# A change to a kernel

A Trainium2 kernel in raw Bass. Each change is traced through the code before it is run; then its result is given, and at the end why.

## The inputs

The reference program's inputs, by name, type and shape:

~~~text
L0_attn_emb: float32 [8, 256, 128]
L0_attn_W1: float32 [128, 128]
L0_attn_W2: float32 [128, 128]
L0_attn_W3: float32 [128, 128]
L0_attn_Wo: float32 [128, 128]
L0_ffn_Wqkv: float32 [6, 128, 3072]
L0_ffn_q_scale: float32 [6, 64]
L0_ffn_k_scale: float32 [6, 64]
L0_ffn_Wo: float32 [6, 1024, 128]
L0_ffn_ln_g: float32 [6, 128]
L0_ffn_ln_b: float32 [6, 128]
L0_ffn_W1: float32 [6, 128, 682]
L0_ffn_b1: float32 [6, 682]
L0_ffn_W2: float32 [6, 341, 128]
L0_ffn_b2: float32 [6, 128]
L0_c: float32 [8, 128]
L0_wmod: float32 [128, 768]
~~~

## The kernel

This version passes the check below. Parts that the changes do not touch are left out, as marked.

~~~python
from contextlib import ExitStack
import concourse.bass as bass
from concourse import mybir
ACT = mybir.ActivationFunctionType
ALU = mybir.AluOpType
AX = mybir.AxisListType
F32 = mybir.dt.float32
BF16 = mybir.dt.bfloat16
F32R = mybir.dt.float32r
P = 128
B, N, E = 8, 256, 128
T = B * N
DEPTH = 6
AH, AD = 8, 16
# ... lines 15 to 17 left out
H, D = 16, 64
INNER = H * D
W = 32
SPAN = 64
U = N // P
HC = H // 2
VD = D + 1
ON = 66
VW = (H // 2) * (D + 1) + 8
HID = 341
HT = [(0, 128), (128, 128), (256, HID - 256)]
SLOTS = DEPTH * B
# ... lines 30 to 34 left out
CREDIT = 8
C_ID, C_MEAN, C_SUM2, C_MASK = 0, 128, 256, 384
C_ROPE = C_MASK + 2 * SPAN
# ... lines 38 to 40 left out
def build(nc, xT, w1s, w2s, w3T, woT, cT, wmod, wqkv, scales, wo, params, w1, w2, consts, out):
    with ExitStack() as ctx:
# ... lines 43 to 48 left out
        mean_w = cst[:, C_MEAN:C_MEAN + P]
# ... lines 50 to 69 left out
        v_sb = sb("v_sb", [P, U, 4, VW])
# ... lines 71 to 75 left out
        rnorm = sb("rnorm", [P, 2 * H])
        rmax = sb("rmax", [P, H])
        rden = sb("rden", [P, H])
# ... lines 79 to 82 left out
        f_y, f_r = f_a1[:, 1, 0:N], f_a1[:, 1, N:2 * N]
        f_sq = f_a2[:, 0:N]
# ... lines 85 to 89 left out
        def take(at, *shape):
            n = 1
            for s in shape:
                n *= s
            assert at + n <= 14 * 1024
            v = arena[:, at:at + n]
            if len(shape) == 2:
                v = v.rearrange("p (a b) -> p a b", a=shape[0])
            elif len(shape) == 3:
                v = v.rearrange("p (a b c) -> p a b c", a=shape[0], b=shape[1])
            return v
        t_cos = take(0, U, 2, INNER)
        t_sin = take(4096, 2, INNER)
        sq = take(6144, 2, INNER)
# ... lines 104 to 110 stand in the diff
        ln_r = take(6144, NC, CH)
        a_h = take(0, T)
        a_q = take(2048, AG, T // 4)
        a_k = take(6144, AG, T // 4)
        a_w1 = take(11264, AG, 2 * AD)
        a_w2 = take(11520, AG, 2 * AD)
        a_w3 = take(11776, E)
        a_wo = take(11904, E)
        a_cT = take(12032, B)
# ... lines 120 to 134 left out
        ps = ctx.enter_context(nc.psum_tensor("ps", [P, 8, 512], F32))
        def pair_of_banks(g):
            return ps[:, 2 * g:2 * g + 2, :]
# ... lines 138 to 144 left out
        a_turned a_pt_ready a_pv a_o_copied a_o_turned a_recip a_o_ready a_out_mm x1_ready h0_ready
        f_shifted f_mean f_centred f_squared f_var f_log f_rstd f_normed f_scaled
        f_high f_split w1_high w1_ready
# ... lines 148 to 155 stand in the diff
            for c in range(NC):
                ready(pe, c)
                pe.matmul(ps[:, c, :], mean_w, src[:, c, :], start=True, stop=True).then_inc(s["ln_mean"], 1)
            for c in range(NC):
                pe.wait_ge(s["ln_squared"], NC * k + c + 1)
                pe.matmul(ps[:, 4 + c, :], mean_w, ln_sq[:, c, :], start=True, stop=True).then_inc(s["ln_var"], 1)
# ... lines 162 to 171 left out
        def ln_scalar(act, k):
# ... lines 173 to 175 left out
            for c in range(NC):
                act.wait_ge(s["ln_var"], NC * k + c + 1)
                act.activation(ln_r[:, c, :], ps[:, 4 + c, :], ACT.Ln, bias=1e-5).then_inc(s["ln_log"], 1)
                act.wait_ge(s["ln_log"], NC * k + c + 1)
                act.activation(ln_r[:, c, :], ln_r[:, c, :], ACT.Exp, scale=-0.5).then_inc(s["ln_rstd"], 1)
        x1_c = x1[:, :].rearrange("p (c t) -> p c t", c=NC)
        credited = """
        f_shifted f_mean f_centred f_squared f_var f_log f_rstd f_normed f_scaled
        f_high f_split w1_high w1_ready
# ... lines 185 to 192 stand in the diff
            return f >> 3
        def of_sequence(h, f, late=0):
            return h[:, bass.ds((f & (B - 1)) * HP + (1 - late), N)]
        def snap(engine, value):
            return value if isinstance(value, int) else engine.snap(value)
        block = ctx.enter_context(nc.Block())
        @block.sync
        def _(sp):
# ... lines 201 to 214 left out
            def load_out(layer):
                sp.wait_ge(s["projected"], CREDIT + B * layer)
# ... lines 217 to 234 left out
            def move_v(pair, m):
# ... lines 236 to 238 left out
                sp.wait_ge(s["v_moved"], moved)
                sp.wait_ge(s["attended"], CREDIT + 2 * n - 2)
                for w in range(4):
                    for c in range(2):
                        lo, hi = max(W * (w - 1), 0), W * (w + 1)
                        sp.dma_start(v_sb[D * c + SPAN - (hi - lo):D * c + SPAN, m, w, 0:H // 2 * VD],
                                     v_nat[lo:hi, c, :, :].rearrange("p h d -> p (h d)"))\
                          .then_inc(s["v_moved"], 16)
            def carry_v(pair):
                moved, done = CREDIT + 16 * (18 * pair + 8), CREDIT + 4 * pair
                sp.wait_ge(s["v_moved"], moved)
                sp.wait_ge(s["attended"], done)
                for c in range(2):
                    sp.dma_start(v_sb[D * c:D * c + W, 1, 0, 0:H // 2 * VD],
                                 v_sb[D * c + W:D * c + SPAN, 0, 3, 0:H // 2 * VD]).then_inc(s["v_moved"], 16)
# ... lines 254 to 278 left out
            for c in range(NC):
                sp.wait_ge(s["final_done"], 2 * c + 2)
                sp.dma_start(out[:, CH * c:CH * c + CH], x1[:, CH * c:CH * c + CH]).then_inc(s["stored"], 16)
            sp.wait_ge(s["stored"], 16 * NC)
        @block.gpsimd
        def _(pool):
            pool.memset(v_sb[:, :, :, :], 1.0).then_inc(s["a_zeroed"], 1)
# ... lines 286 to 299 left out
                pool.wait_ge(s["x_split"], CREDIT + 2 * n + 2)
            def rotate(pair, m, j):
                n = 2 * pair + m
# ... lines 303 to 316 stand in the diff
                                   cst[:, C_ROPE + 4 * D * m:C_ROPE + 4 * D * (m + 1)]
                                   .rearrange("p (k d) -> p k d", k=4), scl[:, :, :], ALU.mult)\
                    .then_inc(s["rope_odd" if m else "rope_even"], B)
            def split_weights(layer, j):
                pool.wait_ge(s["w_high"], CREDIT + 3 * layer + j + 1)
                w = slice(INNER * j, INNER * j + INNER)
# ... lines 323 to 328 left out
            def divide(f):
                pool.wait_ge(s["f_rstd"], CREDIT + f + 1)
                pool.wait_ge(s["f_centred"], CREDIT + f + 1)
                pool.wait_ge(s["f_split"], CREDIT + f)
                pool.tensor_tensor(f_y, f_c, f_r, ALU.mult).then_inc(s["f_normed"], 1)
            def scale_norm(f):
                pool.wait_ge(s["f_normed"], CREDIT + f + 1)
                pool.wait_ge(s["p_n_loaded"], 16 * layer_of(f) + 16)
                pool.sem_inc(s["pool_waited"], 1)
                pool.tensor_scalar(f_y, f_y, par[:, L_G:L_G + 1], par[:, L_B:L_B + 1],
                                   ALU.mult, ALU.add).then_inc(s["f_scaled"], 1)
            def rest(f):
                pool.wait_ge(s["f_high"], CREDIT + f + 1)
                pool.tensor_tensor(f_lo[:, :], f_y, f_hi[:, :].bitcast(F32), ALU.subtract).then_inc(s["f_split"], 1)
            def slot(g, norm=True, ahead=True, more=True, after=None, layer=None):
# ... lines 344 to 350 stand in the diff
                        split_weights(layer, 2)
                    low(g + 1, 1)
                if norm:
                    scale_norm(f)
                if ahead:
# ... lines 356 to 362 stand in the diff
                    if after == 6:
                        split_weights(layer, 1)
                    if more:
# ... lines 366 to 368 left out
                if ahead:
# ... lines 370 to 378 left out
            pool.wait_ge(s["a_v_staged"], 2 * AH)
            pool.memset(v_sb[:, :, :, :], 1.0).then_inc(s["zeroed"], 1)
            low(0, 0)
# ... lines 382 to 388 stand in the diff
            slot(0, norm=False)
            slot(1, norm=False)
            slot(2, after=2, layer=0)
            with pool.Fori(0, DEPTH - 1) as layer:
# ... lines 393 to 409 left out
        def _(pe):
            pe.wait_ge(s["mod_loaded"], 32)
            pe.wait_ge(s["silu_ready"], 1)
            for k in range(6):
                mm = pe.matmul(ps[:, 7, B * k:B * k + B], a_wm[:, E * k:E * k + E], a_sil, start=True, stop=True)
            mm.then_inc(s["mod_mm"], 1)
# ... lines 416 to 422 left out
            for u in range(T // P):
                mm = pe.matmul(ps[:, 4 + u // 4, P * (u % 4):][:, 0:P], a_h[:, P * u:P * u + P], a_w3,
                               start=True, stop=True)
            mm.then_inc(s["a_v_mm"], 1)
            for n, w in enumerate((a_w1, a_w2)):
                for g in range(AG):
# ... lines 429 to 431 left out
                    for j in range(4):
                        mm = pe.matmul(ps[32 * j:32 * j + 32, i % 4, :], w[:, g, :],
                                       a_h[:, CH * j:CH * j + CH], start=True, stop=True)
                    mm.then_inc(s["a_proj"], 1)
# ... lines 436 to 445 left out
            def a_scores(i, k, half):
                pe.wait_ge(s["a_staged"], 2 * i + 2)
                pe.wait_ge(s["a_exped"], CREDIT + 8 * i - 4 + 4 * half)
                for q in range(4):
                    j, c = 2 * half + q % 2, q // 2
                    mm = pe.matmul(ps[:, j, N * c:N * c + N], a_qs[32 * j:32 * j + 32, k, c, :],
                                   a_ks[32 * j:32 * j + 32, k, :], start=True, stop=True,
                                   tile_position=(32 * j, 0))
                mm.then_inc(s["a_scored"], 1)
            def a_turn(i, half):
                pe.wait_ge(s["a_exped"], CREDIT + 8 * i + 4 * half + 4)
                pe.wait_ge(s["a_pt_ready"], CREDIT + 2 * i + half)
                for q in range(4):
                    for kh in range(2):
                        mm = pe.transpose(ps[:, 4 + q // 2, P * (2 * (q % 2) + kh):][:, 0:P],
                                          a_p[:, 4 * half + q, P * kh:P * kh + P], ident)
                mm.then_inc(s["a_turned"], 1)
            def a_attend(i, k):
# ... lines 464 to 467 left out
                for c in range(2):
                    for kh in range(2):
                        for j in range(4):
                            mm = pe.matmul(ps[32 * j:32 * j + 32, 6, P * c:P * c + P], a_vs[:, k, j, kh, :],
                                           a_pt[:, 2 * j + c, kh, :], start=(kh == 0), stop=(kh == 1),
                                           tile_position=(0, 32 * j), skip_group_check=True)
                mm.then_inc(s["a_pv"], 1)
            def a_turn_o(i):
                pe.wait_ge(s["a_o_copied"], i + 1)
                pe.wait_ge(s["a_o_ready"], CREDIT + i)
                for c in range(2):
                    mm = pe.transpose(ps[:, 7, P * c:P * c + P], a_of[:, c, :], ident)
# ... lines 480 to 501 left out
            for b in range(B):
                for c in range(2):
                    mm = pe.matmul(ps[:, b // 2, N * (b % 2) + P * c:][:, 0:P],
                                   a_o[:, b // 2, c, b % 2, :, :].rearrange("p h d -> p (h d)"), a_wo,
                                   start=True, stop=True)
                if b % 2:
                    mm.then_inc(s["a_out_mm"], 1)
# ... lines 509 to 511 left out
            def q(pair, m):
                n = 2 * pair + m
                pe.wait_ge(s["x_split"], CREDIT + 2 * n + 2)
                pe.wait_ge(s["o_copied"], CREDIT + n - 2)
# ... lines 516 to 530 left out
            def project_in(m, j, bank):
# ... lines 532 to 534 left out
                for c in range(2):
                    w = slice(INNER * j + 512 * c, INNER * j + 512 * c + 512)
                    pe.matmul(ps[:, bank + c, :], x_hi[:, m, :], wqkv_lo[:, w], start=False, stop=False)
                    mm = pe.matmul(ps[:, bank + c, :], x_hi[:, m, :], wqkv_hi[:, w], start=False, stop=True)
                return mm
            def turn(bank, c, src):
                width = src.shape[1]
                for t in range(2):
                    r = slice(64 * t, 64 * t + 64)
                    mm = pe.transpose(ps[0:width, bank + t, 64 * c:64 * c + 64], src[r], ident[r, r],
                                      tile_position=(64 * t, 0))
                return mm
            def turn_k(pair, m):
                n = 2 * pair + m
                pe.wait_ge(s["k_scaled"], CREDIT + n + 1)
                if m:
                    pe.wait_ge(s["att_done"], CREDIT + pair)
# ... lines 552 to 558 stand in the diff
                mm.then_inc(s["k_turned"], 1)
# ... lines 560 to 566 stand in the diff
                mm.then_inc(s["q_turned"], 1)
            def scores(pair, m, g):
                n = 2 * pair + m
                if g == 0:
                    pe.wait_ge(s["q_copied"], CREDIT + n + 1)
                    pe.wait_ge(s["k_copied"], CREDIT + n + 1)
                    pe.sem_inc(s["pe_waited"], 1)
# ... lines 574 to 580 left out
                for hh in range(4):
                    for w in range(4):
                        for c in range(2):
                            r = slice(D * c, D * c + D)
                            mm = pe.matmul(ps[W * w:W * w + W, 4 * g + c, SPAN * hh:SPAN * hh + SPAN],
                                           q_t[r, 4 * g + hh, W * w:W * w + W],
                                           k_t[r, 4 * g + hh, P * m + W * w:P * m + W * w + SPAN],
                                           start=False, stop=(hh == 3), skip_group_check=True,
                                           tile_position=(D * c, W * w))
                mm.then_inc(s["scored"], 1)
# ... lines 591 to 628 stand in the diff
                pe.wait_ge(s["centred"], CREDIT + 4 * pair + 5 if not isinstance(pair, int) or pair < SLOTS - 1
                           else CREDIT + 4 * pair + 4)
                for c in range(H // 2):
                    mm = pe.matmul(ps[:, 0, 0:N], wo_sb[:, c, :], o_t[:, c, :], start=(c == 0),
                                   stop=(c == H // 2 - 1), skip_group_check=True)
# ... lines 634 to 645 stand in the diff
                pe.matmul(out, w1_hi[:, k, w], f_lo[:, :], start=False, stop=False, skip_group_check=True)
                return pe.matmul(out, w1_hi[:, k, w], f_hi[:, :], start=False, stop=True, skip_group_check=True)
            def gates_up(f):
                pe.wait_ge(s["f_split"], CREDIT + f + 1)
                pe.wait_ge(s["w1_ready"], CREDIT + f + 1)
                g = f + LAG if not isinstance(f, int) else min(f + LAG, SLOTS - 1)
                pe.wait_ge(s["v_copied"], CREDIT + 2 * g + 2)
                up(ps[:, 7, 0:N], 1, 2).then_inc(s["f_gate_up"], 1)
                pe.wait_ge(s["centred"], CREDIT + 4 * g + 1)
                up(ps[:, 1, 0:N], 1, 0)
                up(ps[:, 1, N:2 * N], 1, 1).then_inc(s["f_gate_up"], 1)
            def values_up(f):
# ... lines 658 to 660 left out
                pe.wait_ge(s["att_done"], CREDIT + (f + LAG if not isinstance(f, int) else min(f + LAG, SLOTS)))
                up(ps[:, 0, 0:N], 0, 2).then_inc(s["f_value_up"], 1)
            def down(f):
                pe.wait_ge(s["f_prod"], CREDIT + 3 * f + 3)
                pe.wait_ge(s["w_2_loaded"], 32 * layer_of(f) + 32)
                for i in range(3):
                    size = HT[i][1]
                    mm = pe.matmul(ps[:, 0, 0:N], w2_sb[0:size, i, :], f_a[0:size, i, :],
                                   start=(i == 0), stop=(i == 2))
                mm.then_inc(s["f_down"], 1)
            def slot(g, out=True, ff=True, ahead=True):
                scores(g, 0, 0)
                scores(g, 0, 1)
                if ahead:
# ... lines 675 to 678 left out
                    project_out(g - 1)
                if ahead:
                    k(g + 1, 0, gates=ff)
# ... lines 682 to 719 stand in the diff
                values_up(f)
                down(f)
            pe.wait_ge(s["zeroed"], 6)
# ... lines 723 to 735 left out
            slot(2, ff=False)
            with pe.Fori(LAG, SLOTS - 1) as g:
                slot(pe.snap(g))
# ... lines 739 to 745 stand in the diff
                last_down(f)
        @block.scalar
        def _(act):
            act.preload_act_table_set("natural_log_exp_and_others")
            act.wait_ge(s["mod_loaded"], 32)
            act.activation(a_sil, a_cT, ACT.Exp, scale=-1.0).then_inc(s["silu_e"], 1)
            act.wait_ge(s["mod_mm"], 1)
            act.activation(mod[:, :, :].rearrange("p k b -> p (k b)"), ps[:, 7, 0:6 * B], ACT.Copy)\
               .then_inc(s["mod_ready"], 1)
            ln_scalar(act, 0)
            def round_weights(layer, j):
# ... lines 757 to 759 left out
                act.activation(wqkv_hi[:, w], wqkv_sb[:, w], ACT.Copy).then_inc(s["w_high"], 1)
# ... lines 761 to 769 left out
            for a in range(4):
                for r in range(4):
                    act.activation(a_v[32 * r:32 * r + 32, :, :, :, 0:AD]
# ... lines 773 to 775 left out
                                   ACT.Copy).then_inc(s["a_v_ready"], 1)
            for g in range(AG):
                act.wait_ge(s["a_summed"], g + 1)
                act.activation(a_k[:, g, :], ps[:, 4 + g % 2, :], ACT.Copy).then_inc(s["a_k_ready"], 1)
            def a_exps(i, half):
                act.wait_ge(s["a_negated"], 2 * i + half + 1)
                act.wait_ge(s["a_turned"], CREDIT + 2 * i - 1 + half)
                for q in range(4):
                    k = 4 * half + q
                    act.activation(a_p[:, k, :], ps[:, 2 * half + q // 2, N * (q % 2):][:, 0:N], ACT.Exp,
                                   bias=a_nmax[:, k:k + 1], scale=AH ** -0.5).then_inc(s["a_exped"], 1)
# ... lines 787 to 814 left out
            def high(pair, m):
# ... lines 816 to 819 left out
                act.activation(x_hi[0:64, m, :], h0[0:64, bass.ds(col + 1, P)], ACT.Copy).then_inc(s["x_high"], 1)
                act.activation(x_hi[64:128, m, :], h0[64:128, bass.ds(col, P)], ACT.Copy).then_inc(s["x_high"], 1)
            def square_of(pair, m, j):
                n = 2 * pair + m
                act.wait_ge(s["roped"], CREDIT + 4 * n + 2 * j + 2)
                act.wait_ge(s["normed"], CREDIT + 2 * n)
                act.activation(sq[:, j, :], pair_of_banks((1, 3)[j]).rearrange("p a b -> p (a b)"),
                               ACT.Square).then_inc(s["squared"], 1)
            def inverse_norms(pair, m):
                n = 2 * pair + m
                act.wait_ge(s["guarded"], CREDIT + n + 1)
                act.activation(norml[:, :], norm2[:, :], ACT.Ln, scale=2.0 ** 24).then_inc(s["logged"], 1)
                act.wait_ge(s["logged"], CREDIT + n + 1)
                act.wait_ge(s["q_scaled"], CREDIT + n)
                act.wait_ge(s["k_scaled"], CREDIT + n)
                act.activation(rnorm[:, :], norml[:, :], ACT.Exp, scale=-0.5, bias=8.317766166719343)\
                   .then_inc(s["inverted"], 1)
            def copy_q(pair, m):
                n = 2 * pair + m
                act.wait_ge(s["q_turned"], CREDIT + n + 1)
                act.wait_ge(s["scored"], CREDIT + 2 * n)
# ... lines 841 to 843 left out
            def copy_k(pair, m):
                n = 2 * pair + m
                act.wait_ge(s["k_turned"], CREDIT + n + 1)
                act.wait_ge(s["scored"], CREDIT + 2 * n)
                src = pair_of_banks(0).rearrange("p t (c k) -> p t c k", c=8)
                act.activation(k_t[:, :, W + P * m:W + P * m + P].rearrange("p c (t k) -> p t c k", t=2), src,
                               ACT.Copy).then_inc(s["k_copied"], 1)
            def copy_v(pair, m):
                act.wait_ge(s["v_proj"], CREDIT + 2 * pair + m + 1)
                act.wait_ge(s["v_moved"], CREDIT + 16 * (18 * pair + 8 * m))
                act.activation(v_nat[:, :, :, 0:D].rearrange("p c h d -> p h c d"),
                               pair_of_banks(3).rearrange("p a (h c d) -> p (a h) c d", h=4, c=2),
                               ACT.Copy).then_inc(s["v_copied"], 1)
            def exps(pair, m, g):
                n = 2 * pair + m
                act.wait_ge(s["centred"], CREDIT + 2 * n + g + 1)
                v = s_sb[:, g, :, :].rearrange("p h k -> p (h k)")
                act.activation(v, v, ACT.Exp).then_inc(s["exped"], 1)
            def copy_p(pair, m):
                n = 2 * pair + m
                act.wait_ge(s["p_turned"], CREDIT + n + 1)
                act.wait_ge(s["attended"], CREDIT + 2 * n)
                act.activation(p_t.rearrange("p c (t k) -> p t c k", t=2),
                               pair_of_banks(2).rearrange("p t (c k) -> p t c k", c=8), ACT.Copy)\
# ... lines 868 to 877 stand in the diff
                act.wait_ge(s["f_centred"], CREDIT + f)
                act.activation(f_x[0:64], of_sequence(h1, f)[0:64], ACT.Copy).then_inc(s["f_shifted"], 1)
                act.activation(f_x[64:128], of_sequence(h1, f, 1)[64:128], ACT.Copy).then_inc(s["f_shifted"], 1)
            def square(f):
                act.wait_ge(s["f_centred"], CREDIT + f + 1)
                act.wait_ge(s["f_var"], CREDIT + f)
                act.activation(f_sq, f_c, ACT.Square).then_inc(s["f_squared"], 1)
# ... lines 885 to 891 stand in the diff
                act.wait_ge(s["f_scaled"], CREDIT + f + 1)
                act.wait_ge(s["f_value_up"], CREDIT + 2 * f)
                act.activation(f_hi[:, :], f_y, ACT.Copy).then_inc(s["f_high"], 1)
            def gates(f):
# ... lines 896 to 898 left out
                for i in (2, 0, 1):
                    size = HT[i][1]
                    if i != 1:
                        act.wait_ge(s["f_gate_up"], CREDIT + 2 * f + (1 if i == 2 else 2))
                    act.activation(f_g[0:size, i, :], ps[0:size, 7 if i == 2 else 1, N * (i % 2):][:, 0:N], ACT.Gelu,
# ... lines 904 to 915 stand in the diff
                if ahead:
                    square_of(g + 1, 0, 0)
                    square_of(g + 1, 0, 1)
# ... lines 919 to 923 left out
                if ahead:
                    copy_v(g + 1, 0)
                    inverse_norms(g + 1, 0)
                exps(g, 1, 0)
                if norm:
                    round_norm(g - 2)
                if after == 6:
                    round_weights(layer, 0)
# ... lines 932 to 952 stand in the diff
                    copy_v(g + 1, 1)
                    inverse_norms(g + 1, 1)
# ... lines 955 to 959 left out
            square_of(0, 0, 0)
            square_of(0, 0, 1)
# ... lines 962 to 995 left out
        def _(dve):
            for name in credited:
                dve.sem_inc(s[name], CREDIT)
            dve.wait_ge(s["silu_e"], 1)
            dve.tensor_scalar(a_sil, a_sil, 1.0, None, ALU.add).then_inc(s["silu_1"], 1)
            dve.wait_ge(s["silu_1"], 1)
            dve.reciprocal(a_sil, a_sil).then_inc(s["silu_r"], 1)
            dve.wait_ge(s["silu_r"], 1)
            dve.tensor_tensor(a_sil, a_sil, a_cT, ALU.mult).then_inc(s["silu_ready"], 1)
# ... lines 1005 to 1102 left out
            def modulate(b):
                dve.wait_ge(s["ln_normed"], NC + b // 2 + 1)
                dve.tensor_scalar(h0[:, HP * b + 1:HP * b + HP], xc[:, N * b:N * b + N], mod[:, 4, b:b + 1],
                                  mod[:, 3, b:b + 1], ALU.mult, ALU.add).then_inc(s["h0_ready"], 1)
            def rope_products(pair, m, j):
# ... lines 1108 to 1111 left out
                dve.wait_ge(s["rope_added"], CREDIT + 2 * n - 1 + j)
                src = pair_of_banks((1, 3)[j])
                tc, ts = rope[:, m, 2 * j, :], rope[:, m, 2 * j + 1, :]
                dve.tensor_tensor(t_cos[:, m, j, :].rearrange("p (h d) -> p h d", h=H),
                                  src.rearrange("p a (h d) -> p (a h) d", h=8),
                                  tc.unsqueeze(1).to_broadcast([P, H, D]), ALU.mult).then_inc(s["roped"], 1)
                dve.tensor_tensor(t_sin[:, j, :].rearrange("p (h s d) -> p h s d", h=H, s=2),
                                  src.rearrange("p a (h s d) -> p (a h) s d", h=8, s=2)[:, :, ::-1, :],
                                  ts.rearrange("p (s d) -> p s d", s=2).unsqueeze(1)
                                  .to_broadcast([P, H, 2, D // 2]), ALU.mult).then_inc(s["roped"], 1)
            def norms(pair, m):
                n = 2 * pair + m
                for j in range(2):
                    dve.wait_ge(s["squared"], CREDIT + 2 * n + 1 + j)
                    dve.wait_ge(s["logged"], CREDIT + n)
                    dve.tensor_reduce(norm2[:, H * j:H * j + H], sq[:, j, :].rearrange("p (h d) -> p h d", h=H),
                                      AX.X, ALU.add).then_inc(s["normed"], 1)
                dve.wait_ge(s["normed"], CREDIT + 2 * n + 2)
                dve.tensor_scalar(norm2[:, :], norm2[:, :], 1e-24, None, ALU.max).then_inc(s["guarded"], 1)
            def centre(pair, m, g):
                n = 2 * pair + m
                dve.wait_ge(s["scored"], CREDIT + 2 * n + g + 1)
                src = pair_of_banks(2 * g)[:, :, 0:4 * SPAN].rearrange("p a (h k) -> p a h k", h=4)
                mx = rmax[:, HC * g:HC * g + HC].rearrange("p (h a) -> p a h", a=2)
                dve.tensor_reduce(mx, src, AX.X, ALU.max)\
                   .then_inc(s["maxed"], 1)
                dve.wait_ge(s["maxed"], CREDIT + 2 * n + g + 1)
# ... lines 1139 to 1156 stand in the diff
                   .then_inc(s["att_done"], 1)
            def subtract_mean(f):
                dve.wait_ge(s["f_mean"], CREDIT + f + 1)
                dve.wait_ge(s["f_normed"], CREDIT + f)
                dve.wait_ge(s["f_squared"], CREDIT + f)
                dve.tensor_tensor(f_c, f_x, ps[:, 1, 0:N], ALU.subtract).then_inc(s["f_centred"], 1)
            def products(f):
                dve.wait_ge(s["f_down"], CREDIT + f)
                dve.wait_ge(s["p_h_loaded"], 16 * layer_of(f) + 16)
                for i in range(3):
# ... lines 1167 to 1171 left out
                    dve.scalar_tensor_tensor(f_a[0:size, i, :], ps[0:size, 0 if i == 2 else 1, N * (i % 2):][:, 0:N],
                                             par[0:size, L_BA + i:L_BA + i + 1], f_g[0:size, i, :],
                                             ALU.add, ALU.mult).then_inc(s["f_prod"], 1)
            def add(f):
                dve.wait_ge(s["f_down"], CREDIT + f + 1)
                dve.wait_ge(s["p_o_loaded"], 16 * layer_of(f) + 16)
                dve.scalar_tensor_tensor(of_sequence(h0, f), ps[:, 0, 0:N], par[:, L_B2:L_B2 + 1],
                                         of_sequence(h1, f), ALU.add, ALU.add).then_inc(s["f_done"], 1)
# ... lines 1180 to 1185 stand in the diff
                if out:
# ... lines 1187 to 1207 stand in the diff
                dve.wait_ge(s["f_done"], CREDIT + SLOTS - B + b + 1)
                dve.scalar_tensor_tensor(x1[:, N * b:N * b + N], h0[:, HP * b + 1:HP * b + HP], gate[:, 1, b:b + 1],
                                         x1[:, N * b:N * b + N], ALU.mult, ALU.add).then_inc(s["final_done"], 1)
# ... lines 1211 to 1234 left out
def constants():
# ... lines 1236 to 1244 left out
    for first in range(2):
        seen = (slot >= place) & (slot <= place + W) & (slot >= W * first * (i % D < W)[:, None])
        at = C_MASK + SPAN * first
# ... lines 1248 to 1254 left out
    scale = (base[None] ** power[:, None]).astype(f)
    cos, sin = np.cos(freqs), np.sin(freqs)
    for m in range(U):
        r = slice(P * m, P * m + P)
        for k, (a, x) in enumerate(((8 * cos * scale, 1), (8 * sin * scale, -1), (cos / scale, 1), (sin / scale, -1))):
            at = C_ROPE + D * (4 * m + k)
# ... lines 1261 to 1264 left out
    both = np.concatenate([np.cos(fr), np.sin(fr) * sign], -1).reshape(AT, AG, 2 * AD)
    c[:, C_ROPE1:] = np.tile(both.transpose(2, 1, 0).reshape(2 * AD, AG * AT), (4, 1))
    return c
def kernel(**inputs):
    import numpy as np
    import concourse.bacc as bacc
    from concourse.bass_utils import run_bass_kernel_spmd
    x = {k: np.asarray(v) for k, v in inputs.items()}
    f = "L0_ffn_"
    def stacked(w):
        w = w.reshape(AG, AD // 2, 2, E)
# ... lines 1276 to 1281 stand in the diff
        "xT": x["L0_attn_emb"].reshape(T, E).T,
        "w1s": stacked(x["L0_attn_W1"]).reshape(E, AG, 2 * AD),
        "w2s": stacked(x["L0_attn_W2"]).reshape(E, AG, 2 * AD),
        "w3T": x["L0_attn_W3"].T,
        "woT": x["L0_attn_Wo"].T.reshape(16, AG, E).transpose(1, 0, 2).reshape(P, E),
        "cT": x["L0_c"].T,
# ... lines 1288 to 1294 stand in the diff
        "w1": x[f + "W1"],
        "w2": x[f + "W2"],
        "consts": constants(),
    }
    arrays = {n: np.ascontiguousarray(a) for n, a in arrays.items()}
# ... lines 1300 to 1302 left out
    out = nc.dram_tensor("out", (E, T), F32, kind="ExternalOutput").ap()
# ... lines 1304 to 1306 left out
~~~

## The check

Each version is built for the chip and then run in the instruction-level simulator with its race detector on. The run must end, and the outputs must be finite and agree with the reference within bounds. A version can fail by a data race, a semaphore race, a deadlock, NaN or inf, wrong values, a read of memory that it has not written, or a refusal by the build. The simulator fills memory that was never written with NaN and refuses most reads of bytes that still belong to an earlier tile.

## Change 1, to the kernel above

~~~diff
--- before.py
+++ after.py
@@ -104,7 +104,6 @@
         q_t = take(8192, H // 2, P)
         s_sb = take(9216, 2, HC, SPAN)
         p_t = take(10240, H // 2, P)
-        o_n = take(11264, INNER)
         o_t = take(12288, H // 2, N)
         ln_xc = take(2048, NC, CH)
         ln_sq = take(4096, NC, CH)
@@ -148,8 +147,8 @@
         f_gate_up f_value_up f_gated f_prod f_down f_done
         w_high wq_ready wk_ready wv_ready rope_even rope_odd x_high x_split q_proj k_proj v_proj squared roped
         normed guarded logged inverted rope_added q_scaled k_scaled q_turned k_turned q_copied k_copied v_copied v_moved
-        scored maxed centred exped p_turned p_copied attended recip o_normed
-        o_turned o_copied projected att_done final_done stored pe_waited pool_waited
+        scored maxed centred exped summed recip p_normed p_turned p_copied attended
+        o_copied projected att_done final_done stored pe_waited pool_waited
         """.split()
         s = {n: sem(n) for n in names}
         def ln_tensor(pe, src, ready, k):
@@ -185,8 +184,8 @@
         f_gate_up f_value_up f_gated f_prod f_down f_done
         w_high wq_ready wk_ready wv_ready rope_even rope_odd x_high x_split q_proj k_proj v_proj squared roped
         normed guarded logged inverted rope_added q_scaled k_scaled q_turned k_turned q_copied k_copied v_copied v_moved
-        scored maxed centred exped p_turned p_copied attended recip o_normed
-        o_turned o_copied projected att_done
+        scored maxed centred exped summed recip p_normed p_turned p_copied attended
+        o_copied projected att_done
         a_scored a_exped a_pt_ready a_o_ready a_pv a_turned
         """.split()
         def layer_of(f):
@@ -303,14 +302,19 @@
                 pool.wait_ge(s["roped"], CREDIT + 4 * n + 2 * j + 2)
                 pool.tensor_tensor(t_cos[:, m, j, :], t_cos[:, m, j, :], t_sin[:, j, :], ALU.add)\
                     .then_inc(s["rope_added"], 1)
-            def scale(pair, m):
+            def scale(pair, m, j):
                 n = 2 * pair + m
                 pool.wait_ge(s["inverted"], CREDIT + n + 1)
-                for j, done in ((0, "q_scaled"), (1, "k_scaled")):
-                    pool.wait_ge(s["rope_added"], CREDIT + 2 * n + j + 1)
-                    x = t_cos[:, m, j, :].rearrange("p (h d) -> p h d", h=H)
-                    pool.tensor_tensor(x, x, rnorm[:, H * j:H * j + H].unsqueeze(2).to_broadcast([P, H, D]),
-                                       ALU.mult).then_inc(s[done], 1)
+                pool.wait_ge(s["rope_added"], CREDIT + 2 * n + j + 1)
+                x = t_cos[:, m, j, :].rearrange("p (h d) -> p h d", h=H)
+                pool.tensor_tensor(x, x, rnorm[:, H * j:H * j + H].unsqueeze(2).to_broadcast([P, H, D]),
+                                   ALU.mult).then_inc(s["k_scaled" if j else "q_scaled"], 1)
+            def normalise(pair, m, g):
+                n = 2 * pair + m
+                pool.wait_ge(s["recip"], CREDIT + 2 * n + g + 1)
+                p = s_sb[:, g, :, :]
+                pool.tensor_tensor(p, p, rden[:, HC * g:HC * g + HC].unsqueeze(2).to_broadcast([P, HC, SPAN]),
+                                   ALU.mult).then_inc(s["p_normed"], 1)
             def table(layer, m):
                 pool.wait_ge(s["w_s_loaded"], 16 * layer + 16)
                 pool.tensor_tensor(rope[:, m, :, :],
@@ -344,7 +348,10 @@
                 f = g - 2
                 if norm:
                     divide(f)
-                scale(g, 1)
+                scale(g, 1, 0)
+                scale(g, 1, 1)
+                normalise(g, 0, 0)
+                normalise(g, 0, 1)
                 if ahead:
                     rotate(g + 1, 0, 0)
                     if after == 7:
@@ -356,7 +363,11 @@
                     rotate(g + 1, 0, 1)
                     if after == 6:
                         table(layer, 0)
-                    scale(g + 1, 0)
+                    scale(g + 1, 0, 0)
+                normalise(g, 1, 0)
+                normalise(g, 1, 1)
+                if ahead:
+                    scale(g + 1, 0, 1)
                     if after == 6:
                         split_weights(layer, 0)
                     rotate(g + 1, 1, 0)
@@ -382,7 +393,8 @@
             low(0, 1)
             rotate(0, 0, 0)
             rotate(0, 0, 1)
-            scale(0, 0)
+            scale(0, 0, 0)
+            scale(0, 0, 1)
             rotate(0, 1, 0)
             low(1, 0)
             rotate(0, 1, 1)
@@ -552,7 +564,7 @@
                     pe.wait_ge(s["f_prod"], CREDIT + 3 * (pair - LAG) + 3)
                 else:
                     pe.wait_ge(s["f_done"], CREDIT + pair - LAG)
-                    pe.wait_ge(s["f_centred"], CREDIT + pair - 1)
+                    pe.wait_ge(s["f_log"], CREDIT + pair - 1)
                 pe.sem_inc(s["pe_waited"], 1)
                 for c in range(H // 2):
                     mm = turn(0, c, t_cos[:, m, 1, P * c:P * c + P])
@@ -560,7 +572,7 @@
             def turn_q(pair, m):
                 n = 2 * pair + m
                 pe.wait_ge(s["q_scaled"], CREDIT + n + 1)
-                pe.wait_ge(s["o_normed"], CREDIT + 2 * n - 1)
+                pe.wait_ge(s["p_copied"], CREDIT + n)
                 pe.sem_inc(s["pe_waited"], 1)
                 for c in range(H // 2):
                     mm = turn(4, c, t_cos[:, m, 0, P * c:P * c + P])
@@ -591,38 +603,31 @@
             def turn_p(pair, m):
                 n = 2 * pair + m
                 pe.wait_ge(s["centred"], CREDIT + 2 * n + 2)
-                pe.wait_ge(s["exped"], CREDIT + 2 * n + 2)
+                pe.wait_ge(s["p_normed"], CREDIT + 2 * n + 2)
                 pe.sem_inc(s["pe_waited"], 1)
                 for h in range(H // 2):
                     mm = turn(4, h, s_sb[:, h // 4, 2 * (h % 4):2 * (h % 4) + 2, :].rearrange("p c k -> p (c k)"))
                 mm.then_inc(s["p_turned"], 1)
-            def attend(pair, m, g, over_q=True):
-                n = 2 * pair + m
-                if g == 0:
-                    pe.wait_ge(s["v_moved"], CREDIT + 16 * (18 * pair + 8 + 10 * m))
-                    pe.wait_ge(s["p_copied"], CREDIT + n + 1)
-                    pe.sem_inc(s["pe_waited"], 1)
-                elif over_q:
+            def attend(pair, m, over_q=True):
+                n = 2 * pair + m
+                pe.wait_ge(s["v_moved"], CREDIT + 16 * (18 * pair + 8 + 10 * m))
+                pe.wait_ge(s["p_copied"], CREDIT + n + 1)
+                if over_q:
                     pe.wait_ge(s["roped"], CREDIT + 4 * n + 10)
                     pe.wait_ge(s["squared"], CREDIT + 2 * n + 5)
-                    pe.sem_inc(s["pe_waited"], 1)
-                for hh in range(4):
-                    for w in range(4):
-                        for c in range(2):
-                            r = slice(D * c, D * c + D)
-                            h = 4 * g + hh
-                            mm = pe.matmul(ps[W * w:W * w + W, 4 - 2 * g + c, ON * hh:ON * hh + ON],
-                                           p_t[r, h, W * w:W * w + W], v_sb[r, m, w, VD * h:VD * h + ON],
-                                           start=True, stop=True, skip_group_check=True,
-                                           tile_position=(D * c, W * w))
-                mm.then_inc(s["attended"], 1)
-            def turn_o(pair, m):
-                n = 2 * pair + m
-                pe.wait_ge(s["o_normed"], CREDIT + 2 * n + 2)
                 pe.sem_inc(s["pe_waited"], 1)
-                for c in range(H // 2):
-                    mm = turn(2, c, o_n[:, P * c:P * c + P])
-                mm.then_inc(s["o_turned"], 1)
+                for g in range(2):
+                    for hh in range(4 * g, 4 * g + 4, 2):
+                        for w in range(4):
+                            for h, c in ((hh, 0), (hh, 1), (hh + 1, 0), (hh + 1, 1)):
+                                r = slice(D * c, D * c + D)
+                                d = D * (h % 2)
+                                at = P * (h // 2) + W * w
+                                mm = pe.matmul(ps[d:d + D, 2 + c, at:at + W],
+                                               v_sb[r, m, w, VD * h:VD * h + D], p_t[r, h, W * w:W * w + W],
+                                               start=True, stop=True, skip_group_check=True,
+                                               tile_position=(D * c, d))
+                    mm.then_inc(s["attended"], 1)
             def project_out(pair):
                 pe.wait_ge(s["o_copied"], CREDIT + 2 * pair + 2)
                 pe.wait_ge(s["w_a_loaded"], 16 * layer_of(pair) + 16)
@@ -634,12 +639,12 @@
                 mm.then_inc(s["projected"], 1)
             def mean(f):
                 pe.wait_ge(s["f_shifted"], CREDIT + 2 * f + 2)
+                pe.wait_ge(s["centred"], CREDIT + 4 * f + 7 if not isinstance(f, int) or f < SLOTS - 1
+                           else CREDIT + 4 * f + 4)
                 pe.matmul(ps[:, 1, 0:N], mean_w, f_x, start=True, stop=True).then_inc(s["f_mean"], 1)
             def variance(f):
                 pe.wait_ge(s["f_squared"], CREDIT + f + 1)
-                pe.wait_ge(s["o_normed"], CREDIT + 4 * SLOTS if isinstance(f, int) and f == SLOTS - 1
-                           else CREDIT + 4 * f + 8)
-                pe.matmul(ps[:, 2, 0:N], mean_w, f_sq, start=True, stop=True).then_inc(s["f_var"], 1)
+                pe.matmul(ps[:, 1, 0:N], mean_w, f_sq, start=True, stop=True).then_inc(s["f_var"], 1)
             def up(out, k, i):
                 w = slice(P * i, P * i + P)
                 pe.matmul(out, w1_lo[:, k, w], f_hi[:, :], start=True, stop=False, skip_group_check=True)
@@ -682,38 +687,32 @@
                 turn_p(g, 0)
                 if ff:
                     values_up(g - LAG)
-                attend(g, 0, 0)
-                attend(g, 0, 1, over_q=ahead)
+                attend(g, 0, over_q=ahead)
                 turn_k(g, 1)
                 turn_q(g, 1)
                 if ahead:
                     v(g + 1, 0)
-                turn_o(g, 0)
                 scores(g, 1, 0)
                 scores(g, 1, 1)
                 if ahead:
                     q(g + 1, 1)
+                if out:
+                    mean(g - 1)
+                if ahead:
                     k(g + 1, 1)
-                turn_p(g, 1)
                 if ff:
                     down(g - LAG)
+                turn_p(g, 1)
                 if out:
-                    mean(g - 1)
-                attend(g, 1, 0)
-                attend(g, 1, 1, over_q=ahead)
+                    variance(g - 1)
+                attend(g, 1, over_q=ahead)
                 if ahead:
                     turn_k(g + 1, 0)
                     turn_q(g + 1, 0)
-                if out:
-                    variance(g - 1)
-                if ahead:
                     v(g + 1, 1)
-                if out:
-                    pe.wait_ge(s["f_log"], CREDIT + g)
-                turn_o(g, 1)
             def last_down(f):
                 pe.wait_ge(s["f_gated"], CREDIT + 3 * f)
-                pe.wait_ge(s["f_centred"], CREDIT + SLOTS)
+                pe.wait_ge(s["f_log"], CREDIT + SLOTS)
                 pe.wait_ge(s["f_prod"], CREDIT + 3 * f)
                 gates_up(f)
                 pe.wait_ge(s["f_done"], CREDIT + f)
@@ -739,7 +738,7 @@
             slot(SLOTS - 1, ahead=False)
             pe.wait_ge(s["f_done"], CREDIT + SLOTS - LAG)
             project_out(SLOTS - 1)
-            pe.wait_ge(s["f_centred"], CREDIT + SLOTS - 1)
+            pe.wait_ge(s["f_log"], CREDIT + SLOTS - 1)
             mean(SLOTS - 1)
             variance(SLOTS - 1)
             for f in range(SLOTS - LAG, SLOTS):
@@ -868,10 +867,10 @@
                    .then_inc(s["p_copied"], 1)
             def copy_o(pair, m):
                 n = 2 * pair + m
-                act.wait_ge(s["o_turned"], CREDIT + n + 1)
+                act.wait_ge(s["attended"], CREDIT + 2 * n + 2)
                 act.wait_ge(s["projected"], CREDIT + pair)
-                act.activation(o_t[:, :, P * m:P * m + P].rearrange("p c (t k) -> p t c k", t=2),
-                               pair_of_banks(1).rearrange("p t (c k) -> p t c k", c=8), ACT.Copy)\
+                act.activation(o_t[:, :, P * m:P * m + P],
+                               pair_of_banks(1).rearrange("p t (c k) -> p (t c) k", c=4), ACT.Copy)\
                    .then_inc(s["o_copied"], 1)
             def shift(f):
                 act.wait_ge(s["att_done"], CREDIT + f + 1)
@@ -885,7 +884,7 @@
             def inverse_deviation(f):
                 act.wait_ge(s["f_var"], CREDIT + f + 1)
                 act.wait_ge(s["f_normed"], CREDIT + f)
-                act.activation(f_r, ps[:, 2, 0:N], ACT.Ln, bias=1e-5).then_inc(s["f_log"], 1)
+                act.activation(f_r, ps[:, 1, 0:N], ACT.Ln, bias=1e-5).then_inc(s["f_log"], 1)
                 act.wait_ge(s["f_log"], CREDIT + f + 1)
                 act.activation(f_r, f_r, ACT.Exp, scale=-0.5).then_inc(s["f_rstd"], 1)
             def round_norm(f):
@@ -904,12 +903,12 @@
                                    bias=par[0:size, L_BG + i:L_BG + i + 1]).then_inc(s["f_gated"], 1)
                 act.preload_act_table_set("natural_log_exp_and_others")
             def slot(g, ff=True, norm=True, out=True, ahead=True, more=True, after=None, layer=None):
+                exps(g, 0, 0)
+                exps(g, 0, 1)
                 if ff:
                     gates(g - LAG)
-                exps(g, 0, 0)
                 if after == 7:
                     round_weights(layer, 2)
-                exps(g, 0, 1)
                 if ahead:
                     high(g + 1, 1)
                 copy_p(g, 0)
@@ -932,21 +931,20 @@
                 if after == 2:
                     round_up(layer)
                 exps(g, 1, 1)
+                if out:
+                    square(g - 1)
                 if more:
                     high(g + 2, 0)
+                if ahead:
+                    square_of(g + 1, 1, 0)
                 copy_p(g, 1)
                 if after == 6:
                     round_weights(layer, 1)
-                if ahead:
-                    square_of(g + 1, 1, 0)
                 if out:
-                    square(g - 1)
+                    inverse_deviation(g - 1)
                 if ahead:
                     square_of(g + 1, 1, 1)
                     copy_k(g + 1, 0)
-                if out:
-                    inverse_deviation(g - 1)
-                if ahead:
                     copy_q(g + 1, 0)
                 copy_o(g, 1)
                 if ahead:
@@ -1139,18 +1137,14 @@
                 dve.wait_ge(s["p_turned"], CREDIT + n)
                 dve.tensor_tensor(s_sb[:, g, :, :].rearrange("p (h a) k -> p a h k", a=2), src,
                                   mx.unsqueeze(3).to_broadcast([P, 2, 4, SPAN]), ALU.subtract).then_inc(s["centred"], 1)
-            def normalise(pair, m, g):
-                n = 2 * pair + m
-                dve.wait_ge(s["attended"], CREDIT + 2 * n + g + 1)
-                o = pair_of_banks(2 - g)[:, :, 0:4 * ON].rearrange("p a (h k) -> p a h k", h=4)
-                rd = rden[:, HC * g:HC * g + HC].rearrange("p (a h) -> p a h", a=2)
-                dve.reciprocal(rd, o[:, :, :, D]).then_inc(s["recip"], 1)
-                dve.wait_ge(s["recip"], CREDIT + 2 * n + g + 1)
-                dve.wait_ge(s["o_turned"], CREDIT + n)
-                dve.tensor_tensor(o_n[:, HC * D * g:HC * D * (g + 1)]
-                                  .rearrange("p (h a d) -> p a h d", a=2, h=4), o[:, :, :, 0:D],
-                                  rd.unsqueeze(3).to_broadcast([P, 2, 4, D]), ALU.mult)\
-                   .then_inc(s["o_normed"], 1)
+            def sums(pair, m, g):
+                n = 2 * pair + m
+                dve.wait_ge(s["exped"], CREDIT + 2 * n + g + 1)
+                dve.wait_ge(s["p_normed"], CREDIT + 2 * n + g - 1)
+                rd = rden[:, HC * g:HC * g + HC]
+                dve.tensor_reduce(rd, s_sb[:, g, :, :], AX.X, ALU.add).then_inc(s["summed"], 1)
+                dve.wait_ge(s["summed"], CREDIT + 2 * n + g + 1)
+                dve.reciprocal(rd, rd).then_inc(s["recip"], 1)
             def residual(pair):
                 dve.wait_ge(s["projected"], CREDIT + pair + 1)
                 dve.tensor_tensor(of_sequence(h1, pair), ps[:, 0, 0:N], of_sequence(h0, pair), ALU.add)\
@@ -1180,6 +1174,8 @@
             def slot(g, out=True, ff=True, ahead=True):
                 centre(g, 0, 0)
                 centre(g, 0, 1)
+                sums(g, 0, 0)
+                sums(g, 0, 1)
                 if ahead:
                     rope_products(g + 1, 0, 0)
                     rope_products(g + 1, 0, 1)
@@ -1187,21 +1183,19 @@
                     residual(g - 1)
                 if ff:
                     products(g - LAG)
-                normalise(g, 0, 0)
-                normalise(g, 0, 1)
                 if ahead:
                     norms(g + 1, 0)
                 centre(g, 1, 0)
                 centre(g, 1, 1)
+                sums(g, 1, 0)
+                if out:
+                    subtract_mean(g - 1)
+                sums(g, 1, 1)
                 if ahead:
                     rope_products(g + 1, 1, 0)
                     rope_products(g + 1, 1, 1)
                 if ff:
                     add(g - LAG)
-                if out:
-                    subtract_mean(g - 1)
-                normalise(g, 1, 0)
-                normalise(g, 1, 1)
                 if ahead:
                     norms(g + 1, 1)
             def final(b):
@@ -1276,6 +1270,8 @@
         return np.stack([w, w[:, :, ::-1]], 1).reshape(AG * 2 * AD, E).T
     def tiles(b):
         return np.pad(b, ((0, 0), (0, 3 * P - HID))).reshape(DEPTH, 3, P).transpose(0, 2, 1)
+    def by_parity(w):
+        return w.reshape(DEPTH, H // 2, 2, D, E).transpose(0, 2, 1, 3, 4).reshape(DEPTH, INNER, E)
     q, k = x[f + "q_scale"], x[f + "k_scale"]
     b1 = x[f + "b1"]
     arrays = {
@@ -1288,7 +1284,7 @@
         "wmod": x["L0_wmod"],
         "wqkv": x[f + "Wqkv"],
         "scales": np.stack([q, np.roll(q, D // 2, 1), k, np.roll(k, D // 2, 1)], 1),
-        "wo": x[f + "Wo"],
+        "wo": by_parity(x[f + "Wo"]),
         "params": np.concatenate([x[f + "ln_g"][:, :, None], x[f + "ln_b"][:, :, None], x[f + "b2"][:, :, None],
                                   x[f + "b2"][:, :, None],
                                   tiles(b1[:, :HID]), tiles(b1[:, HID:])], 2),
~~~

### Trace

**Step 1. Hunks in order.**
- Arena: `o_n` goes; nothing is moved.
- Two semaphore lists: `o_normed`, `o_turned` leave; `summed`, `p_normed` enter names and `credited`.
- Pool: `scale` takes `j`; new `normalise` writes `s_sb` from `rden`; slot order and prologue change.
- PE: `turn_k` waits `f_log`, `turn_q` waits `p_copied`, `turn_p` waits `p_normed`; `attend` writes banks 2 and 3 transposed; `turn_o` goes; `mean` gains a `centred` wait; `variance` moves to bank 1; slot, `last_down` and tail follow.
- ACT: `copy_o` waits `attended` and reads banks 2, 3; `Ln` reads bank 1; `exps` come before `gates`; later calls are reordered.
- DVE: `normalise` becomes `sums`; slot reordered.
- Host: `wo` rows go through `by_parity`.

**Step 2. Does the new product give the right numbers?** `centre` writes heads as `"p (h a) k -> p a h k"`, so head = 2h+c with h = 4g+hh. `turn_p` puts (c k) on partitions, so `p_t[64c+k, h, query]`. In `attend`, `v_sb[r, m, w, VD*h:VD*h+D]` is K=64, M=64 and `p_t[r, h, W*w:W*w+W]` is N=32. The output is [64, 32] at `ps[d:d+D, 2+c, at:at+W]`. For h=5, c=1, w=3: d=64, at=2*128+96=352, bank 3. The maximum is at=3*128+96=480, ending at 512, exactly one bank. All 128 partitions and 512 columns of both banks are written.

`"p t (c k) -> p (t c) k"` makes chunk 4c+h//2, partition 64(h%2)+d. `by_parity` orders rows (c, h, d): row 512c+64h+d, which is chunk 4c+h//2, partition 64(h%2)+d. The old `o_n` was head-major and chunked by P, so `wo_sb` has row P*chunk+p. The layouts meet.

**Step 3. Is the denominator unchanged?** Formerly column D of `v_sb`, set to 1.0 by the memset, summed the exponentials over the span. `sums` reduces `s_sb[:, g, :, :]` over AX.X, 64 keys per head, giving [P, 8], the same sum. Rows are normalised before rather than after the product, which is equal up to rounding.

**Step 4. Operand rules.** Row tile c writes only bank 2+c, so the two row tiles of `attend` never share a bank; the Trainium skill's PSUM page demands that different row tiles do not access one bank at the same time. Heads hh and hh+1 use column tiles 0 and 64 of one bank, on disjoint partitions, which it allows. Positions (64c, 64(h%2)) match the operand starts. Each matmul has start and stop true, so clearing written-bits elsewhere in the bank loses no sum. Pool touches only `s_sb` and `rden`, both SBUF. In-place operands have identical shape.

**Step 5. `s_sb` and `rden`.** For n, g: `exped` 2n+g+1 leads to `summed`, then `recip`, then Pool's multiply, then `p_normed`. `turn_p` needs 2n+2, both halves. The next `centre` needs `p_turned` ≥ n. `rden` half g is rewritten only after `p_normed` ≥ 2n+g-1, which is normalise(n-1, g): 2(n-1)+g+1. At n=0, g=0 that is CREDIT-1, met by credit. `reciprocal(rd, rd)` waits on `summed`, so the same-engine read is covered.

**Step 6. Banks 2, 3.** At slot g, m=0, n=2g: `roped` 8g+10 is rope_products(g+1,0,0), `squared` 4g+5 is square_of(g+1,0,0). At m=1: 8g+14 and 4g+7, the q of (g+1,1). `q(g+1,1)` needs `o_copied` 2g+1, so copy_o(g,0) has read. `q(g+1,0)` needs 2g.

In the last slot `over_q` is false: what orders copy_o(g,0) before attend(g,1)? attend waits `p_copied` n+1, from copy_p(g,1) on ACT. The printed order has copy_p(g,1) late; copy_o(g,0)'s call is left out, between it and copy_p(g,0) by the semaphores' need: `q(g+1,1)` wants it before `exps(g,1,1)` can be reached. ACT is strict FIFO, and the copy_p increment fires at completion, so the earlier read is over.

**Step 7. Banks 4, 5.** They now hold turn_q, scores g=1 and turn_p only. `turn_q(n)` waits `p_copied` n: copy_p(n-1) was the last reader. `turn_p` waits `centred` 2n+2. The old `attend` output there is gone, so `o_normed` has nothing left to guard.

**Step 8. Banks 0, 1.** `mean(g-1)` now follows scores(g,1): its wait 4(g-1)+7 = 4g+3 is centre(g,1,0), the reader of banks 0 and 1. In slot 1 that is 7. `down` moved ahead of `turn_p` and its own waits do not mention `centred`; does it overwrite scores in bank 0? The PE queue passed `mean`'s wait first, and every ff slot printed has `out` true, so bank 0 is read.

`variance` overwrites the mean in bank 1: `f_squared` implies `f_centred`, the last read. `Ln` reads bank 1, and turn_k(g+1,0) waits `f_log` CREDIT+g, exactly inverse_deviation(g-1). Bank 0 there has `f_done` g+1-LAG. At the end: `f_log` SLOTS-1 before mean(47), with `centred` 4*47+4; `last_down` waits `f_log` SLOTS before bank 1 is reused.

**Step 9. Does slot order make a cycle?**
- PE `mean(g-1)` needs `f_shifted` and centre(g,1,0), neither of which waits on later PE work. The `shift` call is in omitted lines; the printed late part of the ACT slot does not hold it, and the old `mean` already needed it before copy_o(g,1).
- DVE: sums(g,1,0) needs exps(g,1,0); subtract_mean needs mean, already past; sums(g,1,1) needs exps(g,1,1).
- ACT reaches exps(g,1,1) through round_norm(g-2), which needs Pool's scale_norm, placed before normalise(g,1,0). No loop there.
- Pool: scale(g+1,0,0) needs inverse_norms(g+1,0), before exps(g,1,0) on ACT.
- PE turn_p(g,1) needs normalise(g,1,1); variance needs square, placed before copy_p(g,1) on ACT. copy_p needs turn_p, which precedes variance. inverse_deviation follows.
- attend(g,1) needs square_of(g+1,1,0), before copy_p. Its rope product needs `rope_added` 4g+5, from rotate(g+1,0,0).
- turn_k(g+1,0) needs scale(g+1,0,1), on Pool after normalise(g,1,1). inverse_norms(g+1,1) needs that same scale, met.
- `exps` ahead of `gates`: turn_p(g,0)'s own waits name no gate result, and values_up comes after it. gates_up needs centre(g,0,0) only.

**Step 10. Counts and leftovers.** `attended` still rises twice per n; copy_o's 2n+2, copy_p's 2n and move_v's 2n-2 hold. `scale` still raises each of `q_scaled`, `k_scaled` once per n. `o_t` reuse waits `projected`.

One open point: `mean` now precedes `down`, so `square` may write `f_sq = f_a2[:, 0:N]` while `down` reads `f_a`. The declarations of `f_a2` and `f_a` are left out; nothing printed says they share bytes.

**Step 11. Weighing.** No fault was found. The riskiest new access is `down` and `mean` over banks 0 and 1 right after scores(g,1,0); it is closed by `pe.wait_ge(s["centred"], CREDIT + 4 * f + 7 ...`. The remaining doubt is the unseen buffers behind `f_sq`. The forecast is a pass.

Verdict before the run: it passes the check (chance of passing: 86 in 100).

### Result

The version passed the check. It also gave the right result on a Trainium2 chip.

## Why change 1 passed

A near version failed with a data race:

~~~text
PsumBankConflict: PSUM bank conflict (core 0): PE WRITE(ps) and the earlier PE WRITE(ps) both use PSUM bank 2, partitions 64-95, and nothing orders them: the earlier instruction is PE instruction #968 and engine PE is only synchronized with PE instructions through #966. PSUM collision: two Tensor Engine matmuls from different row tiles (stationary operands at SBUF partitions 64 and 0, tiling mode 64x64) write the same PSUM bank quadrant (partitions 64-127 and 64-127) without ordering. The PE array runs different row tiles of one tiling mode concurrently; on trn2 this is NRT error 1004 (PSUM_COLLISION) at 4 or more fp32 columns per matmul and silently wrong sums at 1-2 columns.
[cut]
~~~

From that version to this one:

~~~diff
--- before.py
+++ after.py
@@ -622,6 +622,7 @@
                             for h, c in ((hh, 0), (hh, 1), (hh + 1, 0), (hh + 1, 1)):
                                 r = slice(D * c, D * c + D)
-                                d = D * ((c + h) % 2)
-                                mm = pe.matmul(ps[d:d + D, 2 + g, P * (h % 4) + W * w:P * (h % 4) + W * w + W],
+                                d = D * (h % 2)
+                                at = P * (h // 2) + W * w
+                                mm = pe.matmul(ps[d:d + D, 2 + c, at:at + W],
                                                v_sb[r, m, w, VD * h:VD * h + D], p_t[r, h, W * w:W * w + W],
                                                start=True, stop=True, skip_group_check=True,
@@ -1270,7 +1271,6 @@
     def tiles(b):
         return np.pad(b, ((0, 0), (0, 3 * P - HID))).reshape(DEPTH, 3, P).transpose(0, 2, 1)
-    def halves_swapped(w):
-        w = w.reshape(DEPTH, H // 2, 2, D, E)
-        return np.stack([w[:, c, ::-1] if c % 2 else w[:, c] for c in range(H // 2)], 1).reshape(DEPTH, INNER, E)
+    def by_parity(w):
+        return w.reshape(DEPTH, H // 2, 2, D, E).transpose(0, 2, 1, 3, 4).reshape(DEPTH, INNER, E)
     q, k = x[f + "q_scale"], x[f + "k_scale"]
     b1 = x[f + "b1"]
@@ -1285,5 +1285,5 @@
         "wqkv": x[f + "Wqkv"],
         "scales": np.stack([q, np.roll(q, D // 2, 1), k, np.roll(k, D // 2, 1)], 1),
-        "wo": halves_swapped(x[f + "Wo"]),
+        "wo": by_parity(x[f + "Wo"]),
         "params": np.concatenate([x[f + "ln_g"][:, :, None], x[f + "ln_b"][:, :, None], x[f + "b2"][:, :, None],
                                   x[f + "b2"][:, :, None],
~~~

The tightest place is `attend`. It runs two row tiles in turn: `r = slice(D * c, D * c + D)` puts the stationary `v_sb` operand at partition 0 or 64. The loop `for h, c in ((hh, 0), (hh, 1), (hh + 1, 0), (hh + 1, 1))` issues them with nothing between. The rule, in the message and on the Trainium skill's PSUM page, is that different row tiles of one tiling mode may not write one bank quadrant unordered; software must keep them apart.

The line that does so is `mm = pe.matmul(ps[d:d + D, 2 + c, at:at + W],`. Row tile c owns bank 2+c. The two heads of one c share a row tile and, by `d = D * (h % 2)`, take partitions 0-63 and 64-127.

The near version wrote bank `2 + g` with `d = D * ((c + h) % 2)`. For hh=0, (0, 1) and (1, 0) both give d=64 in bank 2, from operands at 64 and 0. That fits the message's bank 2, stationary partitions 64 and 0 and quadrants 64-127; it is the likely pair, since the message gives only `#968`. Different columns did not help.

Moving c into the bank changes chunk order to 4c + h//2 at partition 64(h%2)+d. `by_parity` sorts the `wo` rows as (c, h, d), and `"p t (c k) -> p (t c) k"` copies the chunks so.

The trace in hindsight. The forecast was right. Step 4 decided it, with "Row tile c writes only bank 2+c"; step 2 settled the layout.

Step 9 is false at "gates_up needs centre(g,0,0) only": it also waits on `f_split`, `w1_ready` and `v_copied`. Step 6 is false at "`q(g+1,1)` wants it before `exps(g,1,1)` can be reached": that exps waits on scores(g,1,1), which PE issues before q(g+1,1). In a slot with `out` true and `after` not 6, the first printed ACT call that cannot finish without q(g+1,1) is square(g-1), whose mean(g-1) PE issues after it; square_of(g+1,1,0) then needs its result. Both are ahead of copy_p(g,1), so the conclusion stands.

Step 3 is inexact at "set to 1.0 by the memset": `move_v` copies all `H // 2 * VD` columns, column D included, from `v_nat` over the memset, so in the moved rows the ones came from `v_nat`, whose column D is filled in left-out lines. The sum is the same.

Step 6 on copy_o's place, step 9 on the `shift` call and step 10 on `f_sq` rested on left-out lines; the pass settles step 10's doubt as far as the check reaches.

To carry over. When a change re-tiles PE matmuls so that row tiles alternate, list bank and partitions per row tile, and check that no two row tiles of one tiling mode meet unordered in one bank quadrant, even at different columns. If the bank index changes, recheck the order of the weights that consume the result.
